# A change to a kernel

A Trainium2 kernel in raw Bass. Each change is traced through the code before it is run; then its result is given, and at the end why.

## The inputs

The reference program's inputs, by name, type and shape:

~~~text
x: float32 [3125, 1024]
src: int32 [50000]
dst: int32 [50000]
L0_gnn_W: float32 [1024, 1024]
L0_gnn_att_src: float32 [4, 256]
L0_gnn_att_dst: float32 [4, 256]
L0_gnn_bias: float32 [1024]
L0_ffn_Wp: float32 [1024, 1024]
L0_ffn_sim_matrix: float32 [8, 1024]
L0_ffn_temperature: float32 []
L0_ffn_W1: float32 [8, 1024, 512]
L0_ffn_b1: float32 [8, 512]
L0_ffn_W2: float32 [8, 512, 1024]
L0_ffn_b2: float32 [8, 1024]
~~~

## The kernel

This version passes the check below. Parts that the changes do not touch are left out, as marked.

~~~python
from contextlib import ExitStack
import concourse.bass as bass
from concourse import mybir
F32 = mybir.dt.float32
I32 = mybir.dt.int32
U32 = mybir.dt.uint32
F16 = mybir.dt.float16
ALU = mybir.AluOpType
ACT = mybir.ActivationFunctionType
AX = mybir.AxisListType
P = 128
NODES, EDGES, D = 3125, 50000, 1024
HEADS, C = 4, 256
NX, FF = 8, 512
ROWS = 125
BLOCKS = NODES // ROWS
KD, KF = D // P, FF // P
TILES = -(-EDGES // P)
VISITS = TILES + BLOCKS
# ... lines 20 to 22 left out
HI = -(-NODES // P)
# ... lines 24 to 27 left out
PAIRS = 2 * NODES
# ... lines 29 to 35 left out
FAR = 4096.0
# ... lines 37 to 60 left out
def early(i, n):
    return isinstance(i, int) and i < n
# ... lines 63 to 99 left out
def program(nc, x, src, dst, W, att_src, att_dst, bias, Wp, sim, temp, W1, b1, W2, b2, out):
# ... lines 101 to 106 left out
    xp_d = dram("projected", (NODES, 2 * D), F16)
    own_d = dram("projected_f32", (NODES, D))
    st_d = dram("node_terms", (NODES, 4 * HEADS), F16)
    x2n_d = dram("x_after_gnn_normed", (NODES, 2 * D), F16)
# ... lines 111 to 118 left out
    with ctx:
# ... lines 120 to 139 left out
        srcT = sbuf(edge_ctx, "srcT", [P, VISITS], I32)
# ... lines 141 to 160 left out
        with ExitStack() as c:
# ... lines 162 to 199 left out
            s_chain, s_cnt, s_cntps, s_idx = sem("ix_chain"), sem("ix_cnt"), sem("ix_cntps"), sem("ix_idx")
# ... lines 201 to 214 left out
            with nc.Block() as block:
# ... lines 216 to 244 left out
                def _(pool):
# ... lines 246 to 271 left out
                    def rows_by_visit():
                        pool.wait_ge(s_idx, 1)
# ... lines 274 to 349 left out
                def _(dve):
                    link = Chain(dve, s_chain)
                    dve.memset(e_i[0], 0).then_inc(s_pad, 1)
                    dve.memset(e_i[1], NODES).then_inc(s_pad, 1)
# ... lines 354 to 386 left out
                    def node_sums(i):
# ... lines 388 to 391 left out
                        for heads, done in (((2, 3), s_att_far), ((0, 1), s_att_sum)):
                            if done is s_att_sum:
                                dve.wait_ge(s_xa, i + 1)
                            for h in heads:
                                for n in range(2):
                                    sl = slice(h * C, (h + 1) * C)
                                    ins = dve.scalar_tensor_tensor(att_junk[:, n, sl], pj_ps[0:ROWS, p, sl], 1.0 / WS, att_b[:, n, sl], ALU.mult, ALU.mult,
# ... lines 399 to 404 left out
                    def visits():
# ... lines 406 to 414 left out
                        dve.tensor_copy(tile_i[:, :], tile_v[:, :]).then_inc(s_idx, 1)
# ... lines 416 to 423 left out
                    def edge_numbers():
# ... lines 425 to 440 left out
                        dve.tensor_scalar(outV[:, 0, :], fV[:, 3, :], 0.0, FAR, ALU.is_lt, ALU.mult)
                        link(dve.tensor_scalar(outV[:, 1, :], fV[:, 3, :], float(ROWS), FAR, ALU.is_ge, ALU.mult))
                        link(dve.tensor_tensor(outV[:, 0, :], outV[:, 0, :], outV[:, 1, :], ALU.add))
                        dve.tensor_tensor(fV[:, 0, :], fV[:, 0, :], outV[:, 0, :], ALU.add).then_inc(s_vals, 1)
                    def turned_numbers(n):
                        dve.wait_ge(s_tr_ix, n + 1)
                        t = (srcT, hiT, dlocT)[n]
# ... lines 448 to 578 left out
        with ExitStack() as c:
# ... lines 580 to 613 left out
            with nc.Block() as block:
# ... lines 615 to 624 left out
                def _(dve):
# ... lines 626 to 630 left out
                    def body(i, j, p):
                        for q in range(GR):
# ... lines 633 to 636 left out
                            sl = slice(v, v + 4) if isinstance(v, int) else bass.ds(v, 4)
                            dve.wait_ge(s_hioh, n + 1)
                            if not early(n, 1):
# ... lines 640 to 644 left out
                            dve.tensor_reduce(sT[:, sl, :], pick[:, :, :, :], AX.X, ALU.add).then_inc(s_got, 1)
# ... lines 646 to 661 left out
                def _(pool):
                    def body(n, p):
                        if not early(n, 2):
# ... lines 665 to 685 left out
                def _(pe):
# ... lines 687 to 698 left out
                    def body(i, j, p):
                        pe.wait_ge(s_oh, i + 1)
                        for q in range(GR):
# ... lines 702 to 706 left out
                            if not early(n, 2):
# ... lines 708 to 713 left out
                            if not early(n, 2):
# ... lines 715 to 719 left out
                            if early(i, 2):
# ... lines 721 to 797 left out
                            fwd = w == 0
                            turn = (lambda a: a) if fwd else (lambda a: a[:, ::-1])
                            data = sV if fwd else run2
                            res = run2 if fwd else run
                            end = ROW4 - 1 if fwd else 0
                            f_id, l_id = (ids[:, 0:1], ids[:, 1:2]) if fwd else (ids[:, 1:2], ids[:, 0:1])
                            k = cc[:, w, :]
                            for h in range(HEADS):
                                ins = dve.tensor_tensor_scan(turn(res[:, h, :]), turn(pen[:, w, :]), turn(data[:, h, :]), -BIG, ALU.add, ALU.max)
                            link(ins)
                            dve.tensor_copy(last4[:, w, 0, :], res[:, :, end]).then_inc(s_dq, 1)
                            dve.wait_ge(s_pq, 4 * w + 1)
                            link(dve.tensor_tensor(k[:, 0:1], flat(q_ps)[0:VP, 0:1], f_id, ALU.is_equal))
                            link(dve.tensor_tensor(k[:, 1:2], f_id, l_id, ALU.is_equal))
                            link(dve.tensor_tensor(k[:, 2:3], k[:, 0:1], k[:, 1:2], ALU.mult))
                            link(dve.tensor_scalar(k[:, 3:5], k[:, 0:3:2], -1.0, BIG, ALU.add, ALU.mult))
                            link(dve.tensor_copy(last4[:, w, 1, :], k[:, 4:5].broadcast_to([VP, HEADS])))
                            dve.tensor_copy(k[:, 8:9], k[:, 4:5]).then_inc(s_dq, 1)
                            dve.wait_ge(s_pq, 4 * w + 2)
                            dve.tensor_copy(sm[:, w, 0, :], flat(r_ps)[0:HEADS, 0:VP])
                            link(dve.tensor_copy(sm[:, w, 1, :], flat(r_ps)[0:HEADS, P:P + VP]))
                            dve.tensor_tensor_scan(turn(sm[:, w, 2, :]), turn(sm[:, w, 1, :]), turn(sm[:, w, 0, :]), -BIG, ALU.add, ALU.max).then_inc(s_dq, 1)
                            dve.wait_ge(s_pq, 4 * w + 3)
                            dve.tensor_copy(carry[:, w, 0, :], flat(q_ps)[0:VP, 8:8 + HEADS]).then_inc(s_dq, 1)
                            dve.wait_ge(s_pq, 4 * w + 4)
                            link(dve.tensor_scalar(carry[:, w, 1, :], flat(q_ps)[0:VP, 16:16 + HEADS], k[:, 3:4], None, ALU.add))
                            for h in range(HEADS):
                                ins = dve.tensor_tensor_scan(turn(res[:, h, :]), turn(pen[:, w, :]), turn(data[:, h, :]),
                                                             carry[:, w, 1, h:h + 1], ALU.add, ALU.max)
                            ins.then_inc(s_dq, 1)
                            for n in ((FIRST,), (FIRST + 1, FIRST + 2))[w]:
                                gram_low(dve, n, d_ps[(n - FIRST) % 2])
                            dve.wait_ge(s_dq, 5 * w + 5)
                        for h in range(HEADS):
                            dve.wait_ge(s_tb, h + 1)
                            ins = dve.tensor_copy(mT[:, :, h].rearrange("k (p q) -> k q p", q=4), v_ps[h][:, :, 0:VP])
                        link(ins)
                        t_d = dT[:, :, HEADS:2 * HEADS]
                        dve.tensor_copy(PK[:, :, 0:1], dlocT[:, :].unsqueeze(2))
                        link(dve.tensor_tensor(mx[:, :, :], mT[:, :, :], dT[:, :, 0:HEADS], ALU.max))
                        gram_low(dve, FIRST + 3, d_ps[1])
                        link(dve.tensor_tensor(work[:, 0, :, :], mx[:, :, :], t_d, ALU.add))
                        link(dve.tensor_tensor(work[:, 1, :, :], sT[:, :, :], t_d, ALU.add))
                        fw = work[:, :, :, :].rearrange("k n v h -> k n (v h)")
                        link(dve.scalar_tensor_tensor(fw, fw, SLOPE, fw, ALU.mult, ALU.max))
                        for n in (FIRST + 4, FIRST + 5):
                            gram_low(dve, n, d_ps[(n - FIRST) % 2])
                        link(dve.tensor_tensor(work[:, 0, :, :], work[:, 1, :, :], work[:, 0, :, :], ALU.subtract))
                        dve.tensor_scalar(work[:, 0, :, :], work[:, 0, :, :], 0.0, None, ALU.min).then_inc(s_d, 1)
                        his = [slice(1 + HEADS, 1 + 2 * HEADS), slice(1, 1 + HEADS)]
                        for n, t in enumerate((mx[:, :, :], work[:, 1, :, :])):
                            if n == 1:
                                dve.wait_ge(s_e, 1)
                            lo = slice(his[n].start + SUMS, his[n].stop + SUMS)
                            link(dve.tensor_copy(PK[:, :, his[n]], t))
                            dve.tensor_tensor(PK[:, :, lo], t, PK[:, :, his[n]], ALU.subtract)
                        for n in range(FIRST + 6, len(PIECES)):
                            gram_low(dve, n, d_ps[(n - FIRST) % 2])
        load_ctx.close()
        early_ctx.close()
        acc_ctx = ExitStack()
        acc = sbuf(acc_ctx, "acc", [ROWS, BLOCKS, D])
        sacc = sbuf(acc_ctx, "sacc", [ROWS, BLOCKS, 2 * SUMS])
        with ExitStack() as c:
            rows = sbuf(c, "rows", [P, 8, 2, D], F16)
            O = sbuf(c, "O", [P, 4, 1 + 2 * HEADS, P], F16)
            pk = sbuf(c, "pk", [P, 2, 4, PACK])
            pk16 = sbuf(c, "pk16", [P, 2, 4, 1 + WIDE], F16)
            idx = sbuf(c, "idx", [P, 2, 4], I32)
            main_ps = psum(c, "main_ps", [P, D])
            small_ps = psum(c, "small_ps", [P, 512])
            s_idx, s_done, s_pk, s_seen = sem("ms_idx"), sem("ms_done"), sem("ms_pk"), sem("ms_seen")
            s_oh, s_hi, s_lo = sem("ms_onehot"), sem("ms_hi"), sem("ms_lo")
            s_row = [sem(f"ms_row{k}") for k in range(8)]
            GROUPS = VISITS // 4
            with nc.Block() as block:
                @block.gpsimd
                def _(pool):
                    def body(i, j, p):
                        sl = slice(4 * i, 4 * i + 4) if isinstance(i, int) else bass.ds(4 * i, 4)
# ... lines 878 to 884 stand in the diff
                                wait_apart(pool, s_met, s_done, 4 * i - 7 + k)
                            pool.indirect_dma_start(
# ... lines 887 to 893 stand in the diff
                @block.vector
                def _(dve):
                    def take(b):
                        for n in range(2):
                            half = slice(n * 512, (n + 1) * 512)
# ... lines 899 to 905 stand in the diff
                        if not early(i, 2):
                            dve.wait_ge(s_done, 4 * (i - 1))
# ... lines 908 to 914 stand in the diff
                                dve.wait_ge(s_done, v - 3)
                            dve.tensor_scalar(O[:, k, 0, :], iota16[:, :], pk[:, p, k, 0:1], None,
                                              ALU.is_equal).then_inc(s_oh, 1)
                            dve.wait_ge(s_oh, v + 1)
                            for h in range(HEADS):
                                ins = dve.tensor_scalar(O[:, k, 1 + h, :], O[:, k, 0, :], pk[:, p, k, 1 + h:2 + h],
                                                        None, ALU.mult)
                            ins.then_inc(s_hi, 1)
                            if k % 2 == 1 and not early(v, 2):
                                with dve.If(last_at(k - 1) + last_at(k) > 0):
                                    for u in (k - 1, k):
                                        wait_apart(dve, s_met, s_done, v + u - k - 1)
                                        with dve.If(last_at(u) == 1):
                                            take(block_at(u))
                                        with dve.Else():
                                            dve.nop().then_inc(s_seen, 3)
                                with dve.Else():
                                    dve.nop().then_inc(s_seen, 6)
                    steps(dve, GROUPS, body)
                    dve.wait_ge(s_done, VISITS)
                    take(BLOCKS - 1)
                @block.scalar
                def _(act):
                    def body(i, j, p):
                        for k in range(4):
                            act.wait_ge(s_oh, 4 * i + k + 1)
                            for h in range(HEADS):
                                w = 1 + SUMS + h
                                ins = act.activation(O[:, k, 1 + HEADS + h, :], O[:, k, 0, :], ACT.Copy, scale=pk[:, p, k, w:w + 1])
                            ins.then_inc(s_lo, 1)
                    steps(act, GROUPS, body)
                @block.tensor
                def _(pe):
                    def products(i, j, p, k, first):
                        v = 4 * i + k
                        pe.wait_ge(s_hi, v + 1)
                        pe.wait_ge(s_lo, v + 1)
                        pe.wait_ge(s_row[4 * p + k], 16 * (j + 1))
                        for h in range(HEADS):
                            if first and h % 2 == 0 and not early(v, 1):
                                pe.wait_ge(s_seen, 3 * v - 2 + h // 2)
                            for a, b in ((0, 0), (0, 1), (1, 0)):
                                pe.matmul(main_ps[:, h * C:(h + 1) * C], O[:, k, 1 + HEADS * a + h, :],
                                          rows[:, 4 * p + k, b, h * C:(h + 1) * C],
                                          start=first and h % 2 == 0 and a == b, stop=True, skip_group_check=True)
                        if first and not early(v, 1):
                            pe.wait_ge(s_seen, 3 * v)
                        pe.matmul(small_ps[:, 0:WIDE], O[:, k, 0, :], pk16[:, p, k, 1:1 + WIDE],
                                  start=first, stop=True, skip_group_check=True).then_inc(s_done, 1)
                    def body(i, j, p):
                        _, first_at = visit_word(pe, words, 0, i)
                        for k in range(4):
                            if early(4 * i + k, 1):
                                products(i, j, p, k, True)
                                continue
                            with pe.If(first_at(k) == 1):
                                products(i, j, p, k, True)
                            with pe.Else():
                                products(i, j, p, k, False)
                    steps(pe, GROUPS, body)
        with edge_ctx, acc_ctx:
            with ExitStack() as c:
                xt = sbuf(c, "n_xt", [P, 2, D])
                own = sbuf(c, "n_own", [P, 2, D])
                x2 = sbuf(c, "n_x2", [ROWS, 2, D])
                xn = sbuf(c, "n_xn", [ROWS, 3, D])
                bias_b = sbuf(c, "n_bias", [ROWS, D])
                spare = PK[:, :, :].rearrange("k v n -> k (v n)")
                n_T = 4 * KD * P
                xsT = spare[:, 0:n_T].rearrange("k (p n c r) -> k p n c r", p=2, n=2, c=KD)
                xs = spare[0:ROWS, n_T:n_T + 4 * D].rearrange("k (p n d) -> k p n d", p=2, n=2)
                stat = sbuf(c, "n_stat", [ROWS, 2, 2, 6])
                ln = sbuf(c, "n_ln", [ROWS, 2, 10])
                wk = sbuf(c, "n_wk", [ROWS, 4, BLOCKS, HEADS])
                cn = sbuf(c, "n_cn", [ROWS, 3, BLOCKS])
                tr_ps = c.enter_context(nc.psum_tensor("n_tr", [P, 2, KD, P], F16))
                pj_ps = psum(c, "n_pj", [P, 2, D])
                sc_ps = psum(c, "n_sc", [P, 2, 512])
                s_b, s_ch, s_d, s_e = sem("nd_bias"), sem("nd_chain"), sem("nd_d"), sem("nd_e")
                s_x = [sem(f"nd_x{p}") for p in range(2)]
# ... lines 995 to 1001 left out
                with nc.Block() as block:
# ... lines 1003 to 1024 left out
                    def _(dve):
# ... lines 1026 to 1048 left out
                        def layer_out(i):
# ... lines 1050 to 1054 left out
                            for h in range(HEADS):
                                sl = slice(h * C, (h + 1) * C)
                                ins = dve.scalar_tensor_tensor(x2[:, p, sl], acc[:, i, sl], z_inv[:, i, h:h + 1], own[0:ROWS, p, sl], ALU.mult, ALU.add)
# ... lines 1058 to 1175 left out
        def gather(pool, i, p):
            if not early(i, 2):
# ... lines 1178 to 1181 left out
            pool.indirect_dma_start(out=xg[:, p, :, :].rearrange("k n d -> k (n d)"), out_offset=None, in_=x2n_d[:, :],
                                    in_offset=bass.IndirectOffsetOnAxis(ap=xi[:, p, :], axis=0),
                                    bounds_check=NODES - 1, oob_is_err=False).then_inc(s_g[p], 16)
# ... lines 1185 to 1199 left out
        with ExitStack() as c:
# ... lines 1201 to 1248 left out
            with nc.Block() as block:
# ... lines 1250 to 1284 left out
                def _(dve):
# ... lines 1286 to 1328 left out
                    link(dve.tensor_scalar(pad_i[:, 1, :], pad_i[:, 0, :], -P, None, ALU.bitwise_and))
# ... lines 1330 to 1341 left out
                    link(dve.tensor_scalar(slot_i[:, 2, :], slot_i[:, 0, :], P - 1, None, ALU.bitwise_and))
# ... lines 1343 to 1358 left out
                    link(dve.tensor_scalar(tok, inv_ps[:, 0:XTILES], float(ROWS), float(NODES), ALU.mult, ALU.add))
# ... lines 1360 to 1407 left out
        with expert_ctx, ExitStack() as c:
# ... lines 1409 to 1433 left out
            def split(eng, part, i, e, flag, flag_ago):
                half = WPIECES // 2
                if early(i, 2):
# ... lines 1437 to 1445 left out
            with nc.Block() as block:
                @block.sync
                def _(sp):
                    def body(i, j, p):
                        e, _, _, _, _, ahead = tile_word(sp, i)
                        if not early(i, 2):
                            wait_apart(sp, s_met, s_ob, i - 1)
                        sp.dma_start(b2_t[:, p, :], b2[bass.ds(e, 1), :].rearrange("a d -> (a d)").partition_broadcast(P)).then_inc(s_b2[p], 16)
                        if early(i, 1):
# ... lines 1455 to 1463 left out
                def _(pool):
                    def fetch(i, j, p):
                        if not early(i, 2):
# ... lines 1467 to 1470 left out
                        if not early(i, 2):
# ... lines 1472 to 1474 left out
                        pool.indirect_dma_start(out=y[:, p, :], out_offset=None, in_=out[:, :],
                                                in_offset=bass.IndirectOffsetOnAxis(ap=xi[:, 2 + p, :], axis=0),
                                                bounds_check=NODES - 1, oob_is_err=False).then_inc(s_y[p], 16)
                    def put(i, p):
                        wait_apart(pool, s_met, s_eo, i + 1)
                        pool.indirect_dma_start(out=out[:, :], out_offset=bass.IndirectOffsetOnAxis(ap=xi[:, 2 + p, :], axis=0),
                                                in_=y[:, p, :], in_offset=None,
                                                bounds_check=NODES - 1, oob_is_err=False).then_inc(s_st[p], 16)
                    def body(i, j, p):
                        if not (isinstance(i, int) and i >= XTILES - 2):
                            gather(pool, i + 2, p)
                        if not early(i, 1):
# ... lines 1487 to 1496 left out
                def _(dve):
# ... lines 1498 to 1505 left out
                    def body(i, j, p):
                        e, _, _, flag, flag_ago, _ = tile_word(dve, i)
                        dve.wait_ge(s_h, i + 1)
                        if not early(i, 1):
# ... lines 1510 to 1514 left out
                        if not early(i, 1):
                            take(i - 1, j - 1 + p, 1 - p)
                        if early(i, 1):
# ... lines 1518 to 1524 left out
                def _(act):
                    def take_x(i, p):
                        act.wait_ge(s_tr, i + 1)
                        if not early(i, 2):
                            act.wait_ge(s_h, i - 1)
                        act.activation(xgT[:, p, :, :, :], tr_ps[:, :, :, :], ACT.Copy).then_inc(s_xT, 1)
                    def body(i, j, p):
                        e, _, _, flag, flag_ago, _ = tile_word(act, i)
                        act.wait_ge(s_hb, i + 1)
                        if not early(i, 1):
# ... lines 1535 to 1542 left out
                        if not early(i, 2):
                            act.wait_ge(s_o, i - 1)
                        act.activation(hT[:, p, :, :, :], ht_ps[:, :, :, :], ACT.Copy).then_inc(s_hT, 1)
                        if early(i, 1):
                            act.wait_ge(s_w1, 32)
                            high(act, range(WPIECES), 1, second_f)
                        elif not (isinstance(i, int) and i == XTILES - 1):
                            act.wait_ge(s_o, i)
                            if early(i, 2):
# ... lines 1552 to 1556 left out
                def _(pe):
                    def turn(i, p, g):
                        pe.wait_ge(s_g[p], g)
                        if not early(i, 1):
                            pe.wait_ge(s_xT, i)
                        turn_parts(pe, tr_ps, xg[:, p, :, :], ident16).then_inc(s_tr, 1)
                    def first(i, p):
# ... lines 1564 to 1566 left out
                        if not early(i, 1):
# ... lines 1568 to 1575 left out
                    def second(i, p, q, n):
                        if n == 0:
                            pe.wait_ge(s_hT, i + 1)
                            if not early(i, 2):
# ... lines 1580 to 1589 left out
                    def turn_h(i):
                        pe.wait_ge(s_lo, i + 1)
                        if not early(i, 1):
# ... lines 1593 to 1597 left out
                    def body(i, j, p):
                        q_ago = first(i, p)
                        if not early(i, 1):
# ... lines 1601 to 1603 left out
                        if not early(i, 1):
# ... lines 1605 to 1630 left out
def kernel(**inputs):
# ... lines 1632 to 1643 left out
    args.append(nc.dram_tensor("out_0_dram", (NODES, D), F32, kind="ExternalOutput").ap())
# ... lines 1645 to 1647 left out
~~~

## The check

Each version is built for the chip and then run in the instruction-level simulator with its race detector on. The run must end, and the outputs must be finite and agree with the reference within bounds. A version can fail by a data race, a semaphore race, a deadlock, NaN or inf, wrong values, a read of memory that it has not written, or a refusal by the build. The simulator fills memory that was never written with NaN and refuses most reads of bytes that still belong to an earlier tile.

## Change 1, to the kernel above

~~~diff
--- before.py
+++ after.py
@@ -878,7 +878,10 @@
                         if not early(i, 2):
                             for k in range(4):
                                 wait_apart(pool, s_met, s_row[4 * p + k], 16 * j)
-                        pool.tensor_copy(idx[:, p, :], srcT[:, sl]).then_inc(s_idx, 1)
+                        if early(i, 2):
+                            pool.tensor_scalar(idx[:, p, :], srcT[:, sl], int(FAR) - 1, None, ALU.bitwise_and).then_inc(s_idx, 1)
+                        else:
+                            pool.tensor_copy(idx[:, p, :], srcT[:, sl]).then_inc(s_idx, 1)
                         wait_apart(pool, s_met, s_idx, i + 1)
                         for k in range(4):
                             if not early(i, 2):
@@ -887,7 +890,6 @@
                                 out=rows[:, 4 * p + k, :, :].rearrange("k n d -> k (n d)"), out_offset=None, in_=xp_d[:, :],
                                 in_offset=bass.IndirectOffsetOnAxis(ap=idx[:, p, k:k + 1], axis=0),
                                 bounds_check=NODES - 1, oob_is_err=False).then_inc(s_row[4 * p + k], 16)
-                    pool.wait_ge(s_pk, 1)
                     pool.wait_ge(s_out[0], 32 * (BLOCKS - BLOCKS // 2))
                     pool.wait_ge(s_out[1], 32 * (BLOCKS // 2))
                     steps(pool, GROUPS, body)
@@ -899,7 +901,6 @@
                             a = acc[:, b, half] if isinstance(b, int) else acc[:, bass.ds(b, 1), half].squeeze(1)
                             dve.tensor_copy(a, main_ps[0:ROWS, half]).then_inc(s_seen, 1)
                         dve.tensor_copy(at(sacc, b), small_ps[0:ROWS, 0:2 * SUMS]).then_inc(s_seen, 1)
-                    dve.memset(rows[:, :, :, :], 0.0).then_inc(s_pk, 1)
                     dve.memset(pk16[:, :, :, PACK:], 0.0)
                     def body(i, j, p):
                         sl = slice(4 * i, 4 * i + 4) if isinstance(i, int) else bass.ds(4 * i, 4)
@@ -908,7 +909,7 @@
                         dve.tensor_copy(pk16[:, p, :, 0:PACK], PK[:, sl, :]).then_inc(s_pk, 1)
                         dve.tensor_copy(pk[:, p, :, :], PK[:, sl, :]).then_inc(s_pk, 1)
                         block_at, last_at = visit_word(dve, words, 1, i)
-                        dve.wait_ge(s_pk, 2 * i + 3)
+                        dve.wait_ge(s_pk, 2 * i + 2)
                         for k in range(4):
                             v = 4 * i + k
                             if not early(i, 1):
~~~

### Trace

1. The hunks in order.
 - Hunk 1 (Pool body): for `early(i, 2)`, `idx[:, p, :]` comes from `tensor_scalar(srcT[:, sl], int(FAR) - 1, None, ALU.bitwise_and)`; otherwise it is the old copy. Both increment `s_idx` by 1.
 - Hunk 2 (Pool): drops `pool.wait_ge(s_pk, 1)`.
 - Hunk 3 (Vector): drops `dve.memset(rows..., 0.0).then_inc(s_pk, 1)`.
 - Hunk 4 (Vector): the wait goes from `2 * i + 3` to `2 * i + 2`.

2. What did the memset of `rows` protect? The gather has `bounds_check=NODES - 1, oob_is_err=False`, so an index above 3124 leaves its row unwritten. The code sets `outV` to FAR where `fV[:, 3, :]` is below 0 or at least ROWS, then adds it to `fV[:, 0, :]`. The order `(srcT, hiT, dlocT)` matches field 0 with the source number. An edge outside the visited block therefore holds source + 4096 and is skipped. Without the memset its first-use row could hold NaN, and 0 * NaN in the matmul is NaN.

3. Does the mask bring each such index into range? `int(FAR) - 1` is 4095, twelve one bits. A source of 3124 stays 3124. Source 3124 + 4096 = 7220, and 7220 & 4095 = 3124. The conditions below 0 and at least 125 exclude each other, so FAR is added at most once. A pad source of 0 gives 4096, which masks to 0. All 128 indices of such a visit are in 0..3124, and each row is fetched.

4. Are all eight slots filled by masked visits? The slot is `4 * p + k`. Trip 0 (p=0) fills slots 0 to 3 and trip 1 (p=1) fills 4 to 7. At i=2 an out-of-range row keeps trip 0's finite data, and at i=103 (GROUPS = 416 // 4 = 104) it keeps data from earlier trips. `steps` is left out. The form of `early` needs i as a Python int for trips 0 and 1, and the `s_done` wait at `4 * i - 7 + k` is written around the same split.

5. Do the extra fetched rows alter sums? An edge outside the block has a local number outside 0..124. The one-hot `is_equal` against `iota16` may match above 124, but only output partitions `0:ROWS` are read by `take`. A finite fp16 row times zero is zero. The projected rows are complete once Pool passes `s_out[0]` and `s_out[1]`, which still stand before `steps`.

6. What did the removed Pool wait order? `s_pk >= 1` meant only that the memset of `rows` was finished, before gathers wrote it. With no memset, the first writers are the gathers themselves. The readers wait on `s_row[4 * p + k]` at `16 * (j + 1)`: 16 for trips 0 and 1. Each slot has its own semaphore, and 16 is the full count for one DMA, as the Trainium skill's DMA page says. Reuse at i=2 still waits for `s_done` at 1 + k, the matmul of visit k.

7. Count `s_pk`. Each trip adds two, from the copies into `pk16` and `pk`. i=0: value 2, wait 2. i=1: 4, wait 4. i=50: 102, wait 102. i=103: 208, wait 208. Previously the memset made each one higher. Keeping 2i+3 would have hung; 2i+2 is the exact total and needs both copies. No other printed wait on `s_pk` remains.

8. The tail memset of `pk16` has no increment in either version. It writes from column PACK on, disjoint from the copy's columns 0:PACK. The Vector queue is in order, and the matmul waits for `s_hi`, incremented by later Vector work behind the `s_pk` wait. The removed memset sat before it, so it never covered these bytes.

9. The new Pool instruction: `srcT` and `idx` are SBUF int32, and shapes are [128, 4] both. No PSUM is touched. The `s_idx` wait of i + 1 precedes the gathers, so index bytes are complete before descriptors read them. Could the build refuse a bitwise op on Pool? The printed bitwise ops run on Vector (`pad_i`, `slot_i`) with integer immediates. The Trainium skill does not say whether GpSimd takes `bitwise_and`; this is the open risk. If it computed in fp32 as plain numbers, values would be off, yet the op is a raw-bit one with int32 in and out.

10. Weighing. The arithmetic, slot coverage and semaphore totals agree. The riskiest new access is the PE read of a first-use row in `rows`, closed by the mask `int(FAR) - 1` over both first trips. The remaining doubt is legality of the Pool bitwise op, which no printed line decides. The expectation is that the version passes.

Verdict before the run: it passes the check (chance of passing: 66 in 100).

### Result

The version was refused by the build.

~~~text
AssertionError: tensor_scalar on nc.gpsimd: op0=bitwise_and and op1=bypass must each be one of bypass, add, subtract, mult, max, min, is_equal, is_gt, is_ge, is_le, is_lt, the Pool engine's TENSOR_SCALAR op set (neuron-cc: NCC_IXCG966 "Instruction engine check failed (Pool)"; a bit-vector op pair is a Vector-engine-only form there, NCC_IBIR766). not_equal and the bit-vector ops run on nc.vector.tensor_scalar; divide, pow, mod and abs_max on neither engine's tensor_scalar
  line 874, in program: @block.gpsimd
  line 895, in _: steps(pool, GROUPS, body)
  line 55, in steps: body(i, i // 2, i % 2)
  line 882, in body: pool.tensor_scalar(idx[:, p, :], srcT[:, sl], int(FAR) - 1, None, ALU.bitwise_and).then_inc(s_idx, 1)
~~~

## Trying a fix

Step 9 left this risk open: line 882 puts `ALU.bitwise_and` on `pool`, outside the message's Pool set. Both first trips need indices at most 3124. `min`, which the set lists, supplies that in one instruction: 7220 becomes 3124, smaller values stay. Other printed bitwise operations use `dve`.

~~~diff
--- before.py
+++ after.py
@@ -880,5 +880,5 @@
                                 wait_apart(pool, s_met, s_row[4 * p + k], 16 * j)
                         if early(i, 2):
-                            pool.tensor_scalar(idx[:, p, :], srcT[:, sl], int(FAR) - 1, None, ALU.bitwise_and).then_inc(s_idx, 1)
+                            pool.tensor_scalar(idx[:, p, :], srcT[:, sl], float(NODES - 1), None, ALU.min).then_inc(s_idx, 1)
                         else:
                             pool.tensor_copy(idx[:, p, :], srcT[:, sl]).then_inc(s_idx, 1)
~~~

The refused operation is gone, and every index of trips 0 and 1 names a projected row, so no slot keeps NaN. Edges outside the block now fetch row 3124, whose finite values meet a zero or an unread output partition. Integers this small are exact in fp32. Semaphore counts do not move. What remains is whether the build takes a float immediate with int32 operands on Pool, and whether the left-out `steps` hides a second fault; both look unlikely. Chance of passing: 88 in 100.

The patched version passed the check.

The run confirms that the build takes `min` on Pool with the float immediate `float(NODES - 1)`, and that the outputs stay within bounds; the patched version was not run on a chip. The patch cures the fault for the check and adds no wait. It gives up only the wrap back to each edge's own source: rows outside the block now come from node 3124. That `steps` hands trips 0 and 1 over as Python ints rests on left-out lines.

## Why change 1 failed

The deciding rule comes from the message: the Pool engine's `tensor_scalar` has its own op set, and bit-vector ops are outside it. The `None` second scalar leaves op1 as bypass, which is allowed, so op0 alone is at fault. Before the change Pool made these indices with a plain `tensor_copy`, and the Vector memset of `rows` kept a skipped row finite.

On a chip. The build refuses this version, so no program exists and nothing reaches a chip.

The trace in hindsight. Step 9 reached the deciding line and left it open: it asked "Could the build refuse a bitwise op on Pool?", and step 10 still expected a pass. Step 9 named the printed bitwise calls on `pad_i` and `slot_i`, which run on Vector, but did not count them against the call. It did not mention that before the change the printed Pool compute on this data was `tensor_copy`. Those lines point to the risk but do not prove it; the message states the op set. Step 9's remark that a raw-bit op on int32 would be sound is moot, since the op is not accepted on Pool.

Step 3's masking arithmetic holds, as do the `s_pk` totals of step 7. The patched version keeps those totals and passed with them, but replaces the mask, so no run tested the mask's values.

To carry over. When a change puts a `tensor_scalar` on Pool, check its ALU op against Pool's own set before tracing values: bit-vector ops such as `bitwise_and` are refused there and run on Vector, while `min` is accepted.
